# A change to a kernel

A Trainium2 kernel in raw Bass. Each change is traced through the code before it is run; then its result is given, and at the end why.

## The inputs

The reference program's inputs, by name, type and shape:

~~~text
x: float32 [6250, 256]
src: int32 [200000]
dst: int32 [200000]
edge_type_8: int32 [200000]
L0_gnn_W0: float32 [8, 256, 256]
L0_gnn_b0: float32 [256]
L0_gnn_W1: float32 [8, 256, 256]
L0_gnn_b1: float32 [256]
L0_ffn_W_fx: float32 [256, 512]
L0_ffn_b_fx: float32 [512]
L0_ffn_W_x: float32 [256, 512]
L0_ffn_b_x: float32 [512]
L0_ffn_W_slice: float32 [64, 64]
L0_ffn_b_slice: float32 [64]
L0_ffn_W_q: float32 [64, 64]
L0_ffn_W_k: float32 [64, 64]
L0_ffn_W_v: float32 [64, 64]
L0_ffn_W_out: float32 [512, 256]
L0_ffn_b_out: float32 [256]
L0_ffn_temperature: float32 [1, 8, 1, 1]
~~~

## The kernel

This version passes the check below. Parts that the changes do not touch are left out, as marked.

~~~python
from contextlib import ExitStack, contextmanager
import concourse.bass as bass
from concourse import mybir
ALU = mybir.AluOpType
ACT = mybir.ActivationFunctionType
F32 = mybir.dt.float32
I32 = mybir.dt.int32
AX_X = mybir.AxisListType.X
P = 128
OFFSET = 32
STEP = 64
TILES = 16
QUAD = 4
HALVES = 2
LN_EPS = 1e-5
NORM_EPS = 1e-5
class Chain:
    def __init__(self, engine, semaphore):
        self.engine, self.semaphore, self.base, self.steps = engine, semaphore, 0, 0
    def __call__(self, instruction):
        self.steps += 1
        instruction.then_inc(self.semaphore, 1)
        self.engine.wait_ge(self.semaphore, self.base + self.steps)
    @contextmanager
    def loop(self, count, steps):
        base, before = self.base, self.steps
        with self.engine.Fori(0, count) as i:
            self.base, self.steps = base + before + i * steps, 0
            yield i
            assert self.steps == steps, f"{self.steps} steps"
        self.base, self.steps = base, before + count * steps
def build_program(nc, x, src, dst, edge_type, w0, b0, w1, b1, w_fx, b_fx, w_x, b_x, w_slice, b_slice,
# ... lines 33 to 35 left out
    rels = w0.shape[0]
# ... lines 37 to 41 left out
    blocks = -(-(nodes + OFFSET) // P)
    group = TILES * P
    iters = -(-edges // (HALVES * group))
    groups = iters * HALVES
    full_groups = edges // group
# ... lines 47 to 49 left out
    bank = 512
    banks = row // bank
# ... lines 52 to 57 left out
    with ctx:
        def sb(name, shape, dt=F32):
            return ctx.enter_context(nc.sbuf_tensor(name, shape, dt))
        def ps(name):
            return ctx.enter_context(nc.psum_tensor(name, [P, bank], F32))
        def sem(name):
            return ctx.enter_context(nc.semaphore(name))
        table1 = nc.dram_tensor("table1", [blocks * P * rels + rels, dim], F32).ap()
        table2 = nc.dram_tensor("table2", [blocks * P * rels + rels, dim], F32).ap()
        weights_dram = nc.dram_tensor("slice_weights_t", [blocks, P, inner], F32).ap()
        res = sb("res", [P, blocks, dim])
        edge_row = sb("edge_row", [P, (iters + 1) * slots], I32)
        edge_col = sb("edge_col", [P, (iters + 1) * slots])
        edge_dst = sb("edge_dst", [P, (iters + 1) * slots])
        rows_now = sb("rows_now", [P, HALVES, TILES], I32)
        messages = sb("messages", [P, slots, dim])
        onehot = sb("onehot", [P, HALVES, TILES, P])
        w_rel = sb("w_rel", [P, 2, row])
        bias0 = sb("bias0", [P, dim])
        bias1 = sb("bias1", [P, dim])
# ... lines 78 to 80 left out
        iota = sb("iota", [P, HALVES, P])
        group_base_i = sb("group_base_i", [P, groups], I32)
        group_base = sb("group_base", [P, groups])
        valid = sb("valid", [P, blocks])
        h_block = sb("h_block", [P, dim])
        carry = sb("carry", [P, dim])
        x_t = sb("x_t", [P, 2, dim])
        xn = sb("xn", [P, dim])
        stats = sb("stats", [P, 6])
        moments = sb("moments", [P, 2])
        std = sb("std", [P, 1])
        rstd = sb("rstd", [P, 1])
        newton = sb("newton", [P, 1])
        spread = sb("spread", [P, 2])
        worst_row = sb("worst_row", [1, 1])
        flag = sb("flag", [1, 1], I32)
        dst_now = sb("dst_now", [P, TILES])
        zero_tile = sb("zero_tile", [P, dim + 1])
        x2 = sb("x2", [P, dim])
        xn2 = sb("xn2", [P, dim + 1])
        bias_out = sb("bias_out", [P, dim])
        w_fold = sb("w_fold", [P, 2, inner])
        bias_fold = sb("bias_fold", [P, inner])
        temp = sb("temp", [P, heads])
        b_slice_all = sb("b_slice_all", [P, head])
        logits = sb("logits", [P, inner])
        slice_w = sb("slice_w", [P, inner])
        head_max = sb("head_max", [P, heads])
        head_sum = sb("head_sum", [P, heads])
        weights_t = sb("weights_t", [P, inner])
        w_fx_sb = sb("w_fx_sb", [P, 2, inner])
        b_fx_row = sb("b_fx_row", [1, inner])
        w_out_sb = sb("w_out_sb", [P, pairs, dim])
        diag_w = sb("diag_w", [P, 4, P])
        typ_i = messages[:, 0:13, :].rearrange("p a b -> p (a b)").bitcast(I32)
        dst_i = messages[:, 13:26, :].rearrange("p a b -> p (a b)").bitcast(I32)
        b_x_rows = logits[0:pairs, 0:P]
        b_x_t = slice_w[:, 0:pairs]
        w_x_sb = table_out[:, 1, 0:2 * inner].rearrange("p (k n) -> p k n", k=2)
        w_x_t = table_out[:, 1, 2 * inner:4 * inner].rearrange("p (k n) -> p k n", k=2)
        b_x_wide = weights_t[:, :]
        zeros_row = onehot[0:1, :, :, :].rearrange("p a t c -> p (a t c)")[:, 0:row]
        mes = messages[:, :, :].rearrange("p t d -> p (t d)")
        tokens = mes[:, 0:pairs * (dim + 1)].rearrange("p (q n) -> p q n", q=pairs)
        def stage4(n):
            return mes[:, 1100 + n * inner:1100 + (n + 1) * inner]
# ... lines 127 to 132 left out
        out_slots = 4
        w_in = w_rel[:, :, :].rearrange("p k n -> p (k n)")[:, 0:out_slots * inner].rearrange(
            "p (s n) -> p s n", s=out_slots)
        y_out = table_out[:, 1, 0:out_slots * dim].rearrange("p (s n) -> p s n", s=out_slots)
        ps_sum = [ps("ps_sum0"), ps("ps_sum1")]
        ps_tr = ps("ps_tr")
        ps_x = ps("ps_x")
        ps_q = [ps(f"ps_q{c}") for c in range(banks)]
        s_zero_rows = sem("s_zero_rows")
        s_x = [sem("s_x0"), sem("s_x1")]
        s_edges = sem("s_edges")
        s_bias0 = sem("s_bias0")
        s_small = sem("s_small")
        s_late = sem("s_late")
        s_w0 = sem("s_w0")
        s_w1 = sem("s_w1")
        s_wslot = [sem(f"s_wslot{s}") for s in range(out_slots)]
        s_pool_const = sem("s_pool_const")
        s_pads = sem("s_pads")
        s_const = sem("s_const")
        s_zeros = sem("s_zeros")
        s_diag_zero = sem("s_diag_zero")
        s_zero_row_stored = sem("s_zero_row_stored")
        s_fold_pe = sem("s_fold_pe")
        s_fold_dve = sem("s_fold_dve")
        s_pool_lists = sem("s_pool_lists")
        s_lists = sem("s_lists")
        s_spread = sem("s_spread")
        s_spread_pe = sem("s_spread_pe")
        s_flag = sem("s_flag")
        s_var = sem("s_var")
        s_std = sem("s_std")
        s_xn = sem("s_xn")
        s_tr = sem("s_tr")
        s_tr_copied = sem("s_tr_copied")
        s_tab_mm = [sem(f"s_tab_mm{c}") for c in range(banks)]
        s_tab_sum = [sem(f"s_tab_sum{c}") for c in range(banks)]
        s_relu = sem("s_relu")
        s_stored = [sem("s_stored0"), sem("s_stored1")]
        s_rows = [sem("s_rows0"), sem("s_rows1")]
# ... lines 173 to 207 left out
        (E_TT, E_TOK, E_QKV, E_LOGITS, E_ATTN_T, E_OS, E_MIX) = range(1, 8)
        def hold(engine, semaphore):
            engine.sem_inc(semaphore, 1)
        def at(tile, k, width):
            if isinstance(k, int):
                return tile[:, k * width:(k + 1) * width]
            return tile[:, bass.ds(k * width, width)]
        res_flat = res[:, :, :].rearrange("p k d -> p (k d)")
        def res_at(k):
            return at(res_flat, k, dim)
        def table_rows(table, k):
            view = table[0:blocks * P * rels, :].rearrange("(k p r) o -> k p (r o)", p=P, r=rels)
            return view[k] if isinstance(k, int) else view[bass.ds(k, 1)].rearrange("a p n -> (a p) n")
        block = ctx.enter_context(nc.Block())
        @block.sync
        def _(sp):
            sp.sem_inc(s_w_free, 1)
            def load_x_edges(semaphore):
                sp.dma_start(res[OFFSET:P, 0, :], x[0:P - OFFSET, :]).then_inc(semaphore, 16)
                sp.dma_start(res[0:tail_rows, blocks - 1, :], x[nodes - tail_rows:nodes, :]).then_inc(semaphore, 16)
            def load_x(first, last, semaphore):
                view = x[P - OFFSET:nodes - tail_rows, :].rearrange("(k p) d -> p k d", p=P)
                sp.dma_start(res[:, first:last, :], view[:, first - 1:last - 1, :]).then_inc(semaphore, 16)
            def load_w(w, semaphore):
                for k in range(2):
                    sp.dma_start(w_rel[:, k, :].rearrange("p (r o) -> p r o", r=rels),
                                 w[:, k * P:(k + 1) * P, :].rearrange("r p o -> p r o")).then_inc(semaphore, 16)
            def store_table(n, k, slot, table):
                sp.wait_ge(s_relu, (n + 1) * banks)
                sp.dma_start(table_rows(table, k), table_out[:, slot, :]).then_inc(s_stored[slot], 16)
            def store_weights(k):
                sp.wait_ge(s_w_copied, k + 2)
                view = weights_dram[k] if isinstance(k, int) else \
                    weights_dram[bass.ds(k, 1)].rearrange("a p n -> (a p) n")
                sp.dma_start(view, weights_t[:, :]).then_inc(s_w_stored, 16)
                sp.wait_ge(s_w_stored, (k + 1) * 16)
                sp.sem_inc(s_w_free, 1)
            sp.wait_ge(s_zero_rows, 1)
            load_x_edges(s_x[0])
            load_x(1, 5, s_x[0])
            load_w(w0, s_w0)
            sp.dma_start(bias0[:, :], b0.unsqueeze(0).to_broadcast([P, dim])).then_inc(s_bias0, 16)
            load_x(5, blocks - 1, s_x[1])
            sp.wait_ge(s_zeros, 1)
            for table in (table1, table2):
                sp.dma_start(table[blocks * P * rels:, :].rearrange("(a r) o -> a (r o)", a=1),
                             zeros_row).then_inc(s_zero_row_stored, 16)
            for k in range(2):
                store_table(k, k, k, table1)
            sp.wait_ge(s_pads, 1)
            for i, (tile, values) in enumerate(((edge_row, src), (typ_i, edge_type), (dst_i, dst))):
                view = tile[:, 0:groups * TILES].rearrange("p (g t) -> p g t", t=TILES)
                sp.dma_start(view[:, 0:full_groups, :],
                             values[0:full_groups * group].rearrange("(g p t) -> p g t", p=P, t=TILES)
                             ).then_inc(s_edges, 16)
                sp.dma_start(view[0:rest, full_groups, :],
                             values[full_groups * group:edges].rearrange("(p t) -> p t", t=TILES)
                             ).then_inc(s_edges, 16)
            for k in range(2, 4):
                store_table(k, k, k % 2, table1)
            sp.dma_start(b_x_rows, b_x.rearrange("(q p) -> q p", p=P)).then_inc(s_small, 16)
            sp.dma_start(temp[:, :], temperature.rearrange("a h b c -> (a b c) h").to_broadcast([P, heads])
                         ).then_inc(s_small, 16)
            sp.dma_start(b_slice_all[:, :], b_slice.unsqueeze(0).to_broadcast([P, head])).then_inc(s_small, 16)
            sp.dma_start(bias1[:, :], b1.unsqueeze(0).to_broadcast([P, dim])).then_inc(s_small, 16)
            sp.dma_start(bias_out[:, :], b_out.unsqueeze(0).to_broadcast([P, dim])).then_inc(s_small, 16)
            sp.wait_ge(s_diag_zero, 1)
            for n, w in enumerate((w_slice, w_q, w_k, w_v)):
                for a in range(2):
                    sp.dma_start(diag_w[a * head:(a + 1) * head, n, a * head:(a + 1) * head], w
                                 ).then_inc(s_small, 16)
            sp.dma_start(w_fx_sb[:, :, :], w_fx.rearrange("(k p) n -> p k n", p=P)).then_inc(s_late, 16)
            sp.dma_start(b_fx_row[:, :], b_fx.unsqueeze(0)).then_inc(s_late, 16)
            sp.dma_start(w_out_sb[:, :, :], w_out.rearrange("(q p) n -> p q n", p=P)).then_inc(s_late, 16)
            with sp.Fori(2, blocks // 2) as i:
                for s in range(2):
                    store_table(i * 2 + s, i * 2 + s, s, table1)
            sp.wait_ge(s_tab_mm[banks - 1], blocks)
            load_w(w1, s_w1)
            sp.wait_ge(s_stored[1], 16 * (blocks // 2))
            sp.dma_start(w_x_sb, w_x.rearrange("(k p) n -> p k n", p=P)).then_inc(s_small, 16)
            sp.wait_ge(s_flag, 1)
            general = sp.value_load(flag[0:1, 0:1], min_val=0, max_val=1)
            with sp.If(general == 0):
                with sp.Fori(0, iters) as k:
                    store_table(k + blocks, k, 0, table2)
                store_table(2 * blocks - 1, blocks - 1, 0, table2)
                with sp.Fori(0, iters) as k:
                    store_weights(k)
                store_weights(blocks - 1)
            with sp.Else():
                with sp.Fori(0, blocks) as k:
                    store_table(k + blocks, k, 0, table2)
                sp.wait_ge(s_g_clear, 1)
                load_x_edges(s_g_x)
                load_x(1, blocks - 1, s_g_x)
                with sp.Fori(0, blocks) as k:
                    store_weights(k)
            sp.nop()
            def load_weights(k, slot):
                if not isinstance(k, int) or k >= out_slots:
                    sp.wait_ge(s_o_mm, k - (out_slots - 1))
                view = weights_dram[k] if isinstance(k, int) else \
                    weights_dram[bass.ds(k, 1)].rearrange("a p n -> (a p) n")
                sp.dma_start(w_in[:, slot, :], view).then_inc(s_wslot[slot], 16)
            for k in range(out_slots):
                load_weights(k, k)
# ... lines 315 to 320 left out
        def _(pool):
# ... lines 322 to 334 left out
            pool.iota(iota_i[:, 1, STEP:P], pattern=[[1, STEP]], base=0, channel_multiplier=0
                      ).then_inc(s_pool_const, 1)
            pool.iota(group_base_i[:, :], pattern=[[STEP, groups]], base=0, channel_multiplier=0
                      ).then_inc(s_pool_const, 1)
            step = Chain(pool, s_pool_lists)
            real = slice(0, groups * TILES)
            wrap = slice(iters * slots, (iters + 1) * slots)
            pool.wait_ge(s_pool_const, 9)
            step(pool.tensor_copy(group_base[:, :], group_base_i[:, :]))
            pool.wait_ge(s_edges, 16 * 6)
            step(pool.tensor_scalar(edge_row[:, real], edge_row[:, real], rels, OFFSET * rels, ALU.mult, ALU.add))
            step(pool.tensor_tensor(edge_row[:, real], edge_row[:, real], typ_i[:, real], ALU.add))
            step(pool.tensor_scalar(edge_dst[:, real], dst_i[:, real], float(OFFSET), None, ALU.add))
            step(pool.tensor_tensor(edge_col[:, real].rearrange("p (g t) -> p g t", t=TILES),
                                    edge_dst[:, real].rearrange("p (g t) -> p g t", t=TILES),
                                    group_base[:, :].unsqueeze(2).to_broadcast([P, groups, TILES]), ALU.subtract))
            step(pool.tensor_copy(edge_row[:, wrap], edge_row[:, 0:slots]))
            step(pool.tensor_copy(edge_col[:, wrap], edge_col[:, 0:slots]))
            pool.sem_inc(s_lists, 1)
            def gather(table, slot, half, t, semaphore):
                pool.indirect_dma_start(
                    out=messages[:, slot, :], out_offset=None, in_=table,
                    in_offset=bass.IndirectOffsetOnAxis(ap=rows_now[:, half, t:t + 1], axis=0)
                ).then_inc(semaphore, 16)
            def gather_iteration(table, i):
                for h in range(HALVES):
                    pool.wait_ge(s_rows[h], i + 1)
                    for j in range(half_quads):
                        q = h * half_quads + j
                        pool.wait_ge(s_used[q], i + 1)
                        hold(pool, s_held_pool)
                        for t in range(QUAD):
                            gather(table, q * QUAD + t, h, j * QUAD + t, s_gathered[q])
            pool.wait_ge(s_flag, 1)
            general = pool.value_load(flag[0:1, 0:1], min_val=0, max_val=1)
            pool.wait_ge(s_zero_row_stored, 32)
            for s in range(2):
# ... lines 372 to 378 left out
            with pool.Else():
                for layer, table in enumerate((table1, table2)):
                    if layer:
                        pool.wait_ge(s_stored[0], 16 * (blocks // 2 + blocks))
                    with pool.Fori(0, groups) as g:
                        pool.wait_ge(s_g_rows, g + (layer * groups + 1))
                        pool.wait_ge(s_g_mm, (g + layer * groups) * blocks + 1)
                        hold(pool, s_held_pool)
                        for t in range(TILES):
# ... lines 388 to 390 left out
        def _(act):
            act.sem_inc(s_w_copied, 1)
            def root(m):
                act.wait_ge(s_var, m + 1)
                nc.scalar.activation(std[:, :], moments[:, 1:2], ACT.Sqrt).then_inc(s_std, 1)
            def copy_transposed(m, slot):
                act.wait_ge(s_tr, m + 1)
                nc.scalar.activation(x_t[:, slot, :], ps_tr[:, 0:dim], ACT.Copy).then_inc(s_tr_copied, 1)
            def relu(n, c, slot):
                act.wait_ge(s_tab_sum[c], n + 1)
                part = table_out[:, slot, c * bank:(c + 1) * bank]
                nc.scalar.activation(part, part, ACT.Relu).then_inc(s_relu, 1)
            def table_block(k):
                act.wait_ge(s_tab_mm[banks - 1], k + blocks)
                copy_transposed(k + blocks, 0)
                for c in range(banks):
                    relu(k + blocks, c, 0)
            def ffn_block(k):
                root(k + blocks)
                if isinstance(k, int) and k == 0:
                    act.wait_ge(s_tab_mm[banks - 1], 2 * blocks)
                act.wait_ge(s_logits, k + 1)
                copy_transposed(k + 2 * blocks, 0)
                act.wait_ge(s_shifted, k + 1)
                nc.scalar.activation(logits[:, :], logits[:, :], ACT.Exp).then_inc(s_exp, 1)
                act.wait_ge(s_w_tr, k + 2)
                act.wait_ge(s_w_free, k + 1)
                nc.scalar.activation(weights_t[:, :], ps_x[:, :], ACT.Copy).then_inc(s_w_copied, 1)
            root(0)
            copy_transposed(0, 0)
            def table1_block(n, s, last=False):
                if not last:
                    root(n + 1)
                relu(n, 0, s)
                if not last:
                    if not isinstance(n, int) or n:
                        act.wait_ge(s_tab_mm[banks - 1], n)
                    copy_transposed(n + 1, 1 - s)
                for c in range(1, banks):
                    relu(n, c, s)
# ... lines 431 to 436 left out
            table1_block(blocks - 1, 1, last=True)
            act.wait_ge(s_flag, 1)
            general = act.value_load(flag[0:1, 0:1], min_val=0, max_val=1)
            with act.If(general == 0):
                with act.Fori(0, iters) as k:
                    table_block(k)
                table_block(blocks - 1)
                act.wait_ge(s_tab_mm[banks - 1], 2 * blocks)
                with act.Fori(0, iters) as k:
                    ffn_block(k)
                ffn_block(blocks - 1)
            with act.Else():
                with act.Fori(0, blocks) as k:
                    table_block(k)
                act.wait_ge(s_tab_mm[banks - 1], 2 * blocks)
                with act.Fori(0, blocks) as k:
                    ffn_block(k)
            act.nop()
            act.wait_ge(s_c_dve, C_SHIFTED)
            nc.scalar.activation(attn[:, 0:pairs * head], attn[:, 0:pairs * head], ACT.Exp).then_inc(s_c_exp, 1)
            def store_out(k, slot, semaphore):
                act.wait_ge(s_o_sum, k + 1)
                if isinstance(k, int) and k == 0:
                    act.dma_start(out[0:P - OFFSET, :], y_out[OFFSET:P, slot, :]).then_inc(semaphore, 16)
                elif isinstance(k, int) and k == blocks - 1:
                    act.dma_start(out[nodes - tail_rows:nodes, :], y_out[0:tail_rows, slot, :]
                                  ).then_inc(semaphore, 16)
                else:
                    view = out[P - OFFSET:nodes - tail_rows, :].rearrange("(k p) d -> k p d", p=P)
                    view = view[k - 1] if isinstance(k, int) else \
                        view[bass.ds(k - 1, 1)].rearrange("a p d -> (a p) d")
                    act.dma_start(view, y_out[:, slot, :]).then_inc(semaphore, 16)
            for k in range(out_slots):
                store_out(k, k, s_o_stored[k])
# ... lines 471 to 478 left out
        def _(dve):
            vec = nc.vector
            step = Chain(dve, s_dve_a)
            for semaphore in (*s_sum_free, s_g_added):
                dve.sem_inc(semaphore, 1)
            def layer_norm(source, target, m, free):
                step(vec.bn_stats(stats[:, :], source))
                hold(dve, s_held_dve)
                step(vec.bn_aggr(moments[:, :], stats[:, :]))
                vec.tensor_scalar(moments[:, 1:2], moments[:, 1:2], LN_EPS, None, ALU.add).then_inc(s_var, 1)
                dve.wait_ge(s_std, m + 1)
                step(vec.reciprocal(rstd[:, :], std[:, :]))
# ... lines 491 to 497 left out
            LN_STEPS = 6
            def add_bias(n, slot, bias, stores):
                if not isinstance(stores, int) or stores:
                    dve.wait_ge(s_stored[slot], stores * 16)
                for c in range(banks):
                    dve.wait_ge(s_tab_mm[c], n + 1)
                    vec.tensor_tensor(
                        table_out[:, slot, c * bank:(c + 1) * bank].rearrange("p (r o) -> p r o", o=dim),
                        ps_q[c][:, :].rearrange("p (r o) -> p r o", o=dim),
                        bias[:, :].unsqueeze(1).to_broadcast([P, bank // dim, dim]), ALU.add
                    ).then_inc(s_tab_sum[c], 1)
# ... lines 509 to 512 left out
            vec.memset(typ_i[:, pads], 0)
            vec.memset(dst_i[:, pads], STEP * full_groups).then_inc(s_pads, 1)
            vec.memset(onehot[:, :, :, :], 0.0).then_inc(s_zeros, 1)
            vec.memset(diag_w[:, :, :], 0.0).then_inc(s_diag_zero, 1)
# ... lines 517 to 519 left out
            step(vec.tensor_copy(iota[:, :, :], iota_i[:, :, :]))
            dve.wait_ge(s_x[0], 48)
            layer_norm(res_at(0), xn[:, :], 0, lambda: None)
            dve.wait_ge(s_bias0, 16)
            def table1_block(n, slot, stores, last=False):
                if not last:
                    layer_norm(res_at(n + 1), xn[:, :], n + 1,
                               lambda: dve.wait_ge(s_tr, n + 1))
                add_bias(n, slot, bias0, stores)
            for n in range(4):
                table1_block(n, n % 2, n // 2)
            dve.wait_ge(s_x[1], 16)
            with step.loop(blocks // 2 - 3, 2 * LN_STEPS) as i:
                for s in range(2):
                    table1_block(i * 2 + (4 + s), s, i + 2)
            dve.wait_ge(s_lists, 1)
            vec.tensor_reduce(spread[:, 0:1], edge_col[:, 0:groups * TILES], AX_X, ALU.max)
            step(vec.tensor_reduce(spread[:, 1:2], edge_col[:, 0:groups * TILES], AX_X, ALU.min))
            vec.tensor_scalar(spread[:, 0:1], spread[:, 0:1], float(1 - P), None, ALU.add)
            vec.tensor_scalar(spread[:, 1:2], spread[:, 1:2], -1.0, None, ALU.mult).then_inc(s_spread, 1)
            table1_block(blocks - 2, 0, blocks // 2 - 1)
            dve.wait_ge(s_spread_pe, 1)
            step(vec.tensor_reduce(worst_row[:, :], ps_tr[0:1, 0:2 * P], AX_X, ALU.max))
            vec.tensor_scalar(flag[:, :], worst_row[:, :], 0.0, None, ALU.is_gt).then_inc(s_flag, 1)
            table1_block(blocks - 1, 1, blocks // 2 - 1, last=True)
            def prepare(h, i, k):
                at_half = at(edge_col, k * HALVES + h, TILES)
                vec.tensor_copy(rows_now[:, h, :], at(edge_row, k * HALVES + h, TILES)).then_inc(s_rows[h], 1)
                vec.tensor_tensor(onehot[:, h, :, :], iota[:, h, :].unsqueeze(1).to_broadcast([P, TILES, P]),
                                  at_half.unsqueeze(2).to_broadcast([P, TILES, P]), ALU.is_equal
                                  ).then_inc(s_onehot[h], 1)
            dve.wait_ge(s_zero_row_stored, 32)
            for h in range(HALVES):
                prepare(h, 0, 0)
            dve.wait_ge(s_small, 16 * 14)
            step(vec.tensor_scalar(temp[:, :], temp[:, :], 0.1, 5.0, ALU.max, ALU.min))
            step(vec.reciprocal(temp[:, :], temp[:, :]))
            dve.wait_ge(s_fold_pe, 1)
            vec.tensor_copy(w_x_t[:, 0, :], ps_sum[0][:, :])
            vec.tensor_copy(w_x_t[:, 1, :], ps_sum[1][:, :])
            step(vec.tensor_copy(b_x_t, ps_tr[:, 0:pairs]))
            vec.tensor_copy(b_x_wide.rearrange("p (q n) -> p q n", q=pairs),
                            b_x_t.unsqueeze(2).to_broadcast([P, pairs, P])).then_inc(s_fold_dve, 1)
            dve.wait_ge(s_fold_pe, 2)
            inv_temp = temp[:, :].unsqueeze(2).to_broadcast([P, heads, head])
            for k, source in enumerate((ps_q[0], ps_q[1])):
                vec.tensor_tensor(w_fold[:, k, :].rearrange("p (h g) -> p h g", h=heads),
                                  source[:, :].rearrange("p (h g) -> p h g", h=heads), inv_temp, ALU.mult)
            fold_heads = bias_fold[:, :].rearrange("p (h g) -> p h g", h=heads)
            step(vec.tensor_tensor(fold_heads, ps_q[2][:, :].rearrange("p (h g) -> p h g", h=heads),
                                   b_slice_all[:, :].unsqueeze(1).to_broadcast([P, heads, head]), ALU.add))
            vec.tensor_tensor(fold_heads, fold_heads, inv_temp, ALU.mult).then_inc(s_fold_dve, 1)
            def norm_block(k, last_sums):
                dve.wait_ge(s_tokens, k + 1)
                dve.wait_ge(s_w_tr, k + 1)
                if last_sums is None:
                    step(vec.tensor_copy(x2[:, :], res_at(k)))
                else:
                    step(vec.tensor_tensor(x2[:, :], res_at(k), last_sums, ALU.add))
                step(vec.tensor_tensor(res_at(k), x2[:, :], bias_out[:, :], ALU.add))
                step(vec.tensor_copy(xn2[:, dim:dim + 1], at(valid, k, 1)))
                layer_norm(x2[:, :], xn2[:, 0:dim], k + blocks, lambda: None)
            def softmax_block(k):
# ... lines 583 to 586 left out
                vec.tensor_tensor(by_head, by_head, head_max[:, :].unsqueeze(2).to_broadcast([P, heads, head]),
                                  ALU.subtract).then_inc(s_shifted, 1)
                dve.wait_ge(s_exp, k + 1)
                step(vec.tensor_reduce(head_sum[:, :], by_head, AX_X, ALU.add))
# ... lines 591 to 594 left out
            SOFTMAX_STEPS = 7 + LN_STEPS
            dve.wait_ge(s_flag, 1)
            general = dve.value_load(flag[0:1, 0:1], min_val=0, max_val=1)
            with dve.If(general == 0):
                step = Chain(dve, s_dve_f)
                def combine_first(i, k):
                    last = half_quads - 1
                    dve.wait_ge(s_used[last], i + 2)
                    step(vec.tensor_tensor(h_block[:, :], ps_sum[0][:, 0:dim], carry[:, :], ALU.add))
                    dve.sem_inc(s_sum_free[0], 1)
                    prepare(0, i + 1, k + 1)
                def combine_second(i, k):
                    dve.wait_ge(s_used[quads - 1], i + 2)
                    step(vec.tensor_tensor(h_block[STEP:P, :], h_block[STEP:P, :], ps_sum[1][STEP:P, 0:dim],
                                           ALU.add))
                    step(vec.tensor_copy(carry[0:STEP, :], ps_sum[1][0:STEP, 0:dim]))
                    dve.sem_inc(s_sum_free[1], 1)
                    prepare(1, i + 1, k + 1)
                COMBINE_STEPS = 3
# ... lines 614 to 635 left out
            with dve.Else():
                step = Chain(dve, s_dve_g)
                for layer in range(2):
# ... lines 639 to 646 left out
                    with step.loop(groups, 1 + 3 * blocks) as g:
                        done = (g + layer * groups) * blocks
                        dve.wait_ge(s_g_mm, done + 1)
                        vec.tensor_copy(rows_now[:, 0, :], at(edge_row, g, TILES)).then_inc(s_g_rows, 1)
                        step(vec.tensor_copy(dst_now[:, :], at(edge_dst, g, TILES)))
                        hold(dve, s_held_dve)
# ... lines 653 to 673 left out
            def done():
                dve.sem_inc(s_c_dve, 1)
            def two(tile, a, width):
                return tile.rearrange("p (q n) -> p q n", q=pairs)[a * head:(a + 1) * head, :,
                                                                   a * width:a * width + head]
# ... lines 679 to 729 left out
            def add_residual(k, slot, uses):
                if not isinstance(uses, int) or uses:
                    dve.wait_ge(s_o_stored[slot], uses * 16)
                dve.wait_ge(s_o_mm, k + 1)
                vec.tensor_tensor(y_out[:, slot, :], ps_q[slot][:, 0:dim], res_at(k), ALU.add
                                  ).then_inc(s_o_sum, 1)
# ... lines 736 to 743 left out
        def _(pe):
            mm = nc.tensor.matmul
            for semaphore in (*s_used, s_g_mm, s_logits, s_tokens, s_w_tr):
                pe.sem_inc(semaphore, 1)
            def transpose_into(target, source, size=P):
                return nc.tensor.transpose(target, source, ident[0:size, 0:size])
            def transpose_block(source, m):
                if not isinstance(m, int) or m:
                    pe.wait_ge(s_tr_copied, m)
                for k in range(2):
                    last = transpose_into(ps_tr[:, k * P:(k + 1) * P], source[:, k * P:(k + 1) * P])
                last.then_inc(s_tr, 1)
            def table_bank(n, c, slot):
                if not isinstance(n, int) or n:
                    pe.wait_ge(s_tab_sum[c], n)
                for k in range(2):
                    last = mm(ps_q[c][:, :], x_t[:, slot, k * P:(k + 1) * P],
                              w_rel[:, k, c * bank:(c + 1) * bank], start=(k == 0), stop=(k == 1))
                last.then_inc(s_tab_mm[c], 1)
            pe.wait_ge(s_pool_const, 9)
            pe.wait_ge(s_xn, 1)
            transpose_block(xn, 0)
            pe.wait_ge(s_w0, 32)
            def table1_block(n, s, last=False):
                pe.wait_ge(s_tr_copied, n + 1)
                for c in range(2):
                    table_bank(n, c, s)
                if not last:
                    pe.wait_ge(s_xn, n + 2)
                    transpose_block(xn, n + 1)
                for c in range(2, banks):
                    table_bank(n, c, s)
            for n in range(2):
                table1_block(n, n)
            with pe.Fori(1, blocks // 2 - 1) as i:
                for s in range(2):
                    table1_block(i * 2 + s, s)
            table1_block(blocks - 2, 0)
            pe.wait_ge(s_spread, 1)
            pe.wait_ge(s_tr_copied, blocks)
            for n in range(2):
                last = transpose_into(ps_tr[0:1, n * P:(n + 1) * P], spread[:, n:n + 1])
            last.then_inc(s_spread_pe, 1)
            table1_block(blocks - 1, 1, last=True)
            pe.wait_ge(s_flag, 1)
            pe.wait_ge(s_small, 16 * 14)
            for k in range(2):
                for q in range(pairs):
                    transpose_into(ps_sum[k][:, q * P:(q + 1) * P], w_x_sb[:, k, q * P:(q + 1) * P])
            transpose_into(ps_tr[:, 0:pairs], b_x_rows, pairs).then_inc(s_fold_pe, 1)
            pe.wait_ge(s_fold_dve, 1)
            for k in range(2):
                for q in range(pairs):
                    mm(ps_q[k][:, q * P:(q + 1) * P], w_x_t[:, k, q * P:(q + 1) * P], diag_w[:, 0, :],
                       start=True, stop=True)
            for q in range(pairs):
                last = mm(ps_q[2][:, q * P:(q + 1) * P], b_x_wide[:, q * P:(q + 1) * P], diag_w[:, 0, :],
                          start=True, stop=True)
            last.then_inc(s_fold_pe, 1)
            pe.wait_ge(s_fold_dve, 2)
            general = pe.value_load(flag[0:1, 0:1], min_val=0, max_val=1)
            def sum_half(h, i, between=lambda: None):
                pe.wait_ge(s_onehot[h], i + 1)
                pe.wait_ge(s_sum_free[h], i + 1)
                for j in range(half_quads):
                    if j == half_quads - 1:
                        between()
                    q = h * half_quads + j
                    pe.wait_ge(s_gathered[q], (i + 1) * (16 * QUAD))
                    for u in range(QUAD):
                        t = j * QUAD + u
                        last = mm(ps_sum[h][:, 0:dim], onehot[:, h, t, :], messages[:, h * TILES + t, :],
                                  start=(t == 0), stop=(t == TILES - 1))
                    last.then_inc(s_used[q], 1)
            def table2_block(k):
                pe.wait_ge(s_h, k + 1)
                transpose_block(h_block, k + blocks)
                pe.wait_ge(s_tr_copied, k + (blocks + 1))
                for c in range(banks):
                    table_bank(k + blocks, c, 0)
            def clear_tokens():
                for q in range(pairs):
                    pe.wait_ge(s_tab_sum[q], 2 * blocks)
                    mm(ps_q[q][:, 0:dim + 1], zero_tile[:, 0:P], zero_tile[:, 0:dim + 1], start=True, stop=False)
            def transpose_norm(k):
                pe.wait_ge(s_xn, k + (blocks + 1))
                transpose_block(xn2, k + 2 * blocks)
            def slice_logits(k):
                pe.wait_ge(s_tr_copied, k + (2 * blocks + 1))
                pe.wait_ge(s_w_copied, k + 1)
                for c in range(2):
                    last = mm(ps_x[:, :], x_t[:, 0, c * P:(c + 1) * P], w_fold[:, c, :],
                              start=(c == 0), stop=(c == 1))
                last.then_inc(s_logits, 1)
            def use_weights(k, last_block=False):
                pe.wait_ge(s_slice_w, k + 1)
                for q in range(pairs):
                    last = mm(ps_q[q][:, 0:dim + 1], slice_w[:, q * P:(q + 1) * P], xn2[:, :],
                              start=False, stop=last_block)
                last.then_inc(s_tokens, 1)
                for q in range(pairs):
                    last = transpose_into(ps_x[:, q * P:(q + 1) * P], slice_w[:, q * P:(q + 1) * P])
                last.then_inc(s_w_tr, 1)
            def softmax_block(k, last_block=False):
                transpose_norm(k)
                slice_logits(k)
                use_weights(k, last_block)
            pe.wait_ge(s_w1, 32)
            pe.wait_ge(s_zeros, 2)
            with pe.If(general == 0):
                with pe.Fori(0, iters) as k:
                    for h in range(HALVES):
                        sum_half(h, k)
                    table2_block(k)
                table2_block(blocks - 1)
                clear_tokens()
                for h in range(HALVES):
                    sum_half(h, iters)
                with pe.Fori(0, iters - 1) as k:
                    sum_half(0, k + (iters + 1), lambda: transpose_norm(k))
                    slice_logits(k)
# ... lines 865 to 868 left out
            with pe.Else():
                for layer in range(2):
                    with pe.Fori(0, groups) as g:
                        for j in range(half_quads):
                            pe.wait_ge(s_g_gathered[j], (g + (layer * groups + 1)) * (16 * QUAD))
                        hold(pe, s_held_pe)
                        with pe.Fori(0, blocks) as w:
# ... lines 876 to 890 left out
            pe.nop()
            def part(tile, q):
                return tile[:, q * P:(q + 1) * P]
            pe.wait_ge(s_c_dve, C_TOKENS)
# ... lines 895 to 933 left out
            def output_block(k, slot, uses):
                pe.wait_ge(s_wslot[slot], (uses + 1) * 16)
                if not isinstance(k, int) or k >= out_slots:
                    pe.wait_ge(s_o_sum, k - (out_slots - 1))
                for q in range(pairs):
                    last = mm(ps_q[slot][:, 0:dim], w_in[:, slot, q * P:(q + 1) * P], mix[:, q, :],
                              start=(q == 0), stop=(q == pairs - 1))
                last.then_inc(s_o_mm, 1)
# ... lines 942 to 948 left out
_INS = ['x', 'src', 'dst', 'edge_type_8', 'L0_gnn_W0', 'L0_gnn_b0', 'L0_gnn_W1', 'L0_gnn_b1', 'L0_ffn_W_fx',
        'L0_ffn_b_fx', 'L0_ffn_W_x', 'L0_ffn_b_x', 'L0_ffn_W_slice', 'L0_ffn_b_slice', 'L0_ffn_W_q', 'L0_ffn_W_k',
        'L0_ffn_W_v', 'L0_ffn_W_out', 'L0_ffn_b_out', 'L0_ffn_temperature']
def kernel(**inputs):
# ... lines 953 to 958 left out
    for name in _INS:
        a = _np.ascontiguousarray(inputs[name])
        arrays[f"in_{name}"] = a
        args.append(nc.dram_tensor(f"in_{name}", a.shape, _mybir.dt.from_np(a.dtype), kind="ExternalInput").ap())
    out = nc.dram_tensor("out_0", inputs['x'].shape, _mybir.dt.float32, kind="ExternalOutput").ap()
# ... lines 964 to 967 left out
~~~

## The check

Each version is built for the chip and then run in the instruction-level simulator with its race detector on. The run must end, and the outputs must be finite and agree with the reference within bounds. A version can fail by a data race, a semaphore race, a deadlock, NaN or inf, wrong values, a read of memory that it has not written, or a refusal by the build. The simulator fills memory that was never written with NaN and refuses most reads of bytes that still belong to an earlier tile.

## Change 1, to the kernel above

~~~diff
--- before.py
+++ after.py
@@ -5,6 +5,7 @@
 ACT = mybir.ActivationFunctionType
 F32 = mybir.dt.float32
 I32 = mybir.dt.int32
+AX_ALL = mybir.AxisListType.XYZWC
 AX_X = mybir.AxisListType.X
 P = 128
 OFFSET = 32
@@ -91,8 +92,7 @@
         std = sb("std", [P, 1])
         rstd = sb("rstd", [P, 1])
         newton = sb("newton", [P, 1])
-        spread = sb("spread", [P, 2])
-        worst_row = sb("worst_row", [1, 1])
+        worst = sb("worst", [1, 1])
         flag = sb("flag", [1, 1], I32)
         dst_now = sb("dst_now", [P, TILES])
         zero_tile = sb("zero_tile", [P, dim + 1])
@@ -113,6 +113,7 @@
         w_out_sb = sb("w_out_sb", [P, pairs, dim])
         diag_w = sb("diag_w", [P, 4, P])
         typ_i = messages[:, 0:13, :].rearrange("p a b -> p (a b)").bitcast(I32)
+        distance = messages[:, 0:13, :].rearrange("p a b -> p (a b)")
         dst_i = messages[:, 13:26, :].rearrange("p a b -> p (a b)").bitcast(I32)
         b_x_rows = logits[0:pairs, 0:P]
         b_x_t = slice_w[:, 0:pairs]
@@ -139,12 +140,12 @@
         ps_x = ps("ps_x")
         ps_q = [ps(f"ps_q{c}") for c in range(banks)]
         s_zero_rows = sem("s_zero_rows")
-        s_x = [sem("s_x0"), sem("s_x1")]
+        s_x = [sem("s_x0"), sem("s_x1"), sem("s_x2")]
         s_edges = sem("s_edges")
         s_bias0 = sem("s_bias0")
         s_small = sem("s_small")
         s_late = sem("s_late")
-        s_w0 = sem("s_w0")
+        s_w0 = [sem(f"s_w0_{c}") for c in range(banks)]
         s_w1 = sem("s_w1")
         s_wslot = [sem(f"s_wslot{s}") for s in range(out_slots)]
         s_pool_const = sem("s_pool_const")
@@ -156,9 +157,6 @@
         s_fold_pe = sem("s_fold_pe")
         s_fold_dve = sem("s_fold_dve")
         s_pool_lists = sem("s_pool_lists")
-        s_lists = sem("s_lists")
-        s_spread = sem("s_spread")
-        s_spread_pe = sem("s_spread_pe")
         s_flag = sem("s_flag")
         s_var = sem("s_var")
         s_std = sem("s_std")
@@ -228,10 +226,13 @@
             def load_x(first, last, semaphore):
                 view = x[P - OFFSET:nodes - tail_rows, :].rearrange("(k p) d -> p k d", p=P)
                 sp.dma_start(res[:, first:last, :], view[:, first - 1:last - 1, :]).then_inc(semaphore, 16)
-            def load_w(w, semaphore):
-                for k in range(2):
-                    sp.dma_start(w_rel[:, k, :].rearrange("p (r o) -> p r o", r=rels),
-                                 w[:, k * P:(k + 1) * P, :].rearrange("r p o -> p r o")).then_inc(semaphore, 16)
+            def load_w(w, semaphores):
+                part = rels // banks
+                for c in range(banks):
+                    for k in range(2):
+                        sp.dma_start(w_rel[:, k, c * bank:(c + 1) * bank].rearrange("p (r o) -> p r o", r=part),
+                                     w[c * part:(c + 1) * part, k * P:(k + 1) * P, :].rearrange("r p o -> p r o")
+                                     ).then_inc(semaphores[c], 16)
             def store_table(n, k, slot, table):
                 sp.wait_ge(s_relu, (n + 1) * banks)
                 sp.dma_start(table_rows(table, k), table_out[:, slot, :]).then_inc(s_stored[slot], 16)
@@ -247,24 +248,30 @@
             load_x(1, 5, s_x[0])
             load_w(w0, s_w0)
             sp.dma_start(bias0[:, :], b0.unsqueeze(0).to_broadcast([P, dim])).then_inc(s_bias0, 16)
-            load_x(5, blocks - 1, s_x[1])
+            load_x(5, 13, s_x[1])
             sp.wait_ge(s_zeros, 1)
             for table in (table1, table2):
                 sp.dma_start(table[blocks * P * rels:, :].rearrange("(a r) o -> a (r o)", a=1),
                              zeros_row).then_inc(s_zero_row_stored, 16)
-            for k in range(2):
-                store_table(k, k, k, table1)
+            def load_edges(tile, values, first, last):
+                view = tile[:, 0:groups * TILES].rearrange("p (g t) -> p g t", t=TILES)
+                sp.dma_start(view[:, first:last, :],
+                             values[first * group:last * group].rearrange("(g p t) -> p g t", p=P, t=TILES)
+                             ).then_inc(s_edges, 16)
+            store_table(0, 0, 0, table1)
+            load_x(13, blocks - 1, s_x[2])
+            store_table(1, 1, 1, table1)
             sp.wait_ge(s_pads, 1)
-            for i, (tile, values) in enumerate(((edge_row, src), (typ_i, edge_type), (dst_i, dst))):
+            k = 2
+            for tile, values in ((edge_row, src), (typ_i, edge_type), (dst_i, dst)):
                 view = tile[:, 0:groups * TILES].rearrange("p (g t) -> p g t", t=TILES)
-                sp.dma_start(view[:, 0:full_groups, :],
-                             values[0:full_groups * group].rearrange("(g p t) -> p g t", p=P, t=TILES)
-                             ).then_inc(s_edges, 16)
                 sp.dma_start(view[0:rest, full_groups, :],
                              values[full_groups * group:edges].rearrange("(p t) -> p t", t=TILES)
                              ).then_inc(s_edges, 16)
-            for k in range(2, 4):
-                store_table(k, k, k % 2, table1)
+                for first, last in ((0, full_groups // 2), (full_groups // 2, full_groups)):
+                    store_table(k, k, k % 2, table1)
+                    load_edges(tile, values, first, last)
+                    k += 1
             sp.dma_start(b_x_rows, b_x.rearrange("(q p) -> q p", p=P)).then_inc(s_small, 16)
             sp.dma_start(temp[:, :], temperature.rearrange("a h b c -> (a b c) h").to_broadcast([P, heads])
                          ).then_inc(s_small, 16)
@@ -279,11 +286,11 @@
             sp.dma_start(w_fx_sb[:, :, :], w_fx.rearrange("(k p) n -> p k n", p=P)).then_inc(s_late, 16)
             sp.dma_start(b_fx_row[:, :], b_fx.unsqueeze(0)).then_inc(s_late, 16)
             sp.dma_start(w_out_sb[:, :, :], w_out.rearrange("(q p) n -> p q n", p=P)).then_inc(s_late, 16)
-            with sp.Fori(2, blocks // 2) as i:
+            with sp.Fori(k // 2, blocks // 2) as i:
                 for s in range(2):
                     store_table(i * 2 + s, i * 2 + s, s, table1)
             sp.wait_ge(s_tab_mm[banks - 1], blocks)
-            load_w(w1, s_w1)
+            load_w(w1, [s_w1] * banks)
             sp.wait_ge(s_stored[1], 16 * (blocks // 2))
             sp.dma_start(w_x_sb, w_x.rearrange("(k p) n -> p k n", p=P)).then_inc(s_small, 16)
             sp.wait_ge(s_flag, 1)
@@ -341,7 +348,7 @@
             wrap = slice(iters * slots, (iters + 1) * slots)
             pool.wait_ge(s_pool_const, 9)
             step(pool.tensor_copy(group_base[:, :], group_base_i[:, :]))
-            pool.wait_ge(s_edges, 16 * 6)
+            pool.wait_ge(s_edges, 16 * 9)
             step(pool.tensor_scalar(edge_row[:, real], edge_row[:, real], rels, OFFSET * rels, ALU.mult, ALU.add))
             step(pool.tensor_tensor(edge_row[:, real], edge_row[:, real], typ_i[:, real], ALU.add))
             step(pool.tensor_scalar(edge_dst[:, real], dst_i[:, real], float(OFFSET), None, ALU.add))
@@ -350,7 +357,10 @@
                                     group_base[:, :].unsqueeze(2).to_broadcast([P, groups, TILES]), ALU.subtract))
             step(pool.tensor_copy(edge_row[:, wrap], edge_row[:, 0:slots]))
             step(pool.tensor_copy(edge_col[:, wrap], edge_col[:, 0:slots]))
-            pool.sem_inc(s_lists, 1)
+            step(pool.tensor_scalar(distance[:, real], edge_col[:, real], (P - 1) / 2, None, ALU.subtract))
+            step(pool.tensor_reduce(worst[:, :], distance[:, real], AX_ALL, ALU.abs_max))
+            step(pool.tensor_scalar(flag[:, :], worst[:, :], (P - 1) / 2, None, ALU.is_gt))
+            pool.sem_inc(s_flag, 1)
             def gather(table, slot, half, t, semaphore):
                 pool.indirect_dma_start(
                     out=messages[:, slot, :], out_offset=None, in_=table,
@@ -529,18 +539,13 @@
             for n in range(4):
                 table1_block(n, n % 2, n // 2)
             dve.wait_ge(s_x[1], 16)
-            with step.loop(blocks // 2 - 3, 2 * LN_STEPS) as i:
+            for n in range(4, 12):
+                table1_block(n, n % 2, n // 2)
+            dve.wait_ge(s_x[2], 16)
+            with step.loop(blocks // 2 - 7, 2 * LN_STEPS) as i:
                 for s in range(2):
-                    table1_block(i * 2 + (4 + s), s, i + 2)
-            dve.wait_ge(s_lists, 1)
-            vec.tensor_reduce(spread[:, 0:1], edge_col[:, 0:groups * TILES], AX_X, ALU.max)
-            step(vec.tensor_reduce(spread[:, 1:2], edge_col[:, 0:groups * TILES], AX_X, ALU.min))
-            vec.tensor_scalar(spread[:, 0:1], spread[:, 0:1], float(1 - P), None, ALU.add)
-            vec.tensor_scalar(spread[:, 1:2], spread[:, 1:2], -1.0, None, ALU.mult).then_inc(s_spread, 1)
+                    table1_block(i * 2 + (12 + s), s, i + 6)
             table1_block(blocks - 2, 0, blocks // 2 - 1)
-            dve.wait_ge(s_spread_pe, 1)
-            step(vec.tensor_reduce(worst_row[:, :], ps_tr[0:1, 0:2 * P], AX_X, ALU.max))
-            vec.tensor_scalar(flag[:, :], worst_row[:, :], 0.0, None, ALU.is_gt).then_inc(s_flag, 1)
             table1_block(blocks - 1, 1, blocks // 2 - 1, last=True)
             def prepare(h, i, k):
                 at_half = at(edge_col, k * HALVES + h, TILES)
@@ -548,6 +553,7 @@
                 vec.tensor_tensor(onehot[:, h, :, :], iota[:, h, :].unsqueeze(1).to_broadcast([P, TILES, P]),
                                   at_half.unsqueeze(2).to_broadcast([P, TILES, P]), ALU.is_equal
                                   ).then_inc(s_onehot[h], 1)
+            dve.wait_ge(s_flag, 1)
             dve.wait_ge(s_zero_row_stored, 32)
             for h in range(HALVES):
                 prepare(h, 0, 0)
@@ -763,15 +769,18 @@
             pe.wait_ge(s_pool_const, 9)
             pe.wait_ge(s_xn, 1)
             transpose_block(xn, 0)
-            pe.wait_ge(s_w0, 32)
             def table1_block(n, s, last=False):
                 pe.wait_ge(s_tr_copied, n + 1)
                 for c in range(2):
+                    if isinstance(n, int) and n == 0:
+                        pe.wait_ge(s_w0[c], 32)
                     table_bank(n, c, s)
                 if not last:
                     pe.wait_ge(s_xn, n + 2)
                     transpose_block(xn, n + 1)
                 for c in range(2, banks):
+                    if isinstance(n, int) and n == 0:
+                        pe.wait_ge(s_w0[c], 32)
                     table_bank(n, c, s)
             for n in range(2):
                 table1_block(n, n)
@@ -779,13 +788,7 @@
                 for s in range(2):
                     table1_block(i * 2 + s, s)
             table1_block(blocks - 2, 0)
-            pe.wait_ge(s_spread, 1)
-            pe.wait_ge(s_tr_copied, blocks)
-            for n in range(2):
-                last = transpose_into(ps_tr[0:1, n * P:(n + 1) * P], spread[:, n:n + 1])
-            last.then_inc(s_spread_pe, 1)
             table1_block(blocks - 1, 1, last=True)
-            pe.wait_ge(s_flag, 1)
             pe.wait_ge(s_small, 16 * 14)
             for k in range(2):
                 for q in range(pairs):
@@ -801,6 +804,7 @@
                           start=True, stop=True)
             last.then_inc(s_fold_pe, 1)
             pe.wait_ge(s_fold_dve, 2)
+            pe.wait_ge(s_flag, 1)
             general = pe.value_load(flag[0:1, 0:1], min_val=0, max_val=1)
             def sum_half(h, i, between=lambda: None):
                 pe.wait_ge(s_onehot[h], i + 1)
@@ -848,7 +852,7 @@
                 transpose_norm(k)
                 slice_logits(k)
                 use_weights(k, last_block)
-            pe.wait_ge(s_w1, 32)
+            pe.wait_ge(s_w1, 32 * banks)
             pe.wait_ge(s_zeros, 2)
             with pe.If(general == 0):
                 with pe.Fori(0, iters) as k:
~~~

### Trace

1. The diff, hunk by hunk.
 - `AX_ALL` is a new axis constant.
 - `spread` [P,2] goes, and `worst` [1,1] replaces `worst_row`.
 - `distance` is an F32 view of `messages[:, 0:13, :]`, the bytes of `typ_i`.
 - `s_x` gains a third semaphore, `s_w0` becomes a list per bank, and `s_lists`, `s_spread`, `s_spread_pe` go.
 - `load_w` is split by bank and by k.
 - `load_x(5, blocks - 1)` is split at 13. Edge loads become three per list, interleaved with table stores 2 to 7. The store loop starts at `k // 2`.
 - `load_w(w1, [s_w1] * banks)`.
 - Pool waits for `16 * 9`, then computes `distance`, `worst`, `flag` and raises `s_flag`.
 - DVE unrolls n = 4..11, waits for `s_x[2]`, shortens its loop, drops the spread code, and waits for `s_flag` before `prepare`.
 - PE waits for `s_w0[c]` per bank, drops the spread transposes, and moves its `s_flag` wait to just before `value_load`; the `s_w1` wait becomes `32 * banks`.

2. Weight load shapes. `bias0` is [P, dim], `ps_tr[:, 0:dim]` holds two P-wide halves, so dim = 256. PSUM has 8 banks, and the tensors are 2 + 1 + 1 + `banks`, so banks is at most 4. With `row = rels * dim` suggested by `"p (r o)"`, and `in_edge_type_8` naming 8 relations, row = 2048 and banks = 4. Then `part = 2`, and each destination slice is 512 = 2 * 256 columns. For c = 3, relations 6:8 fill columns 1536:2048. Together the eight DMAs cover the old two exactly.

3. Weight semaphores. Each `s_w0[c]` receives 2 * 16 = 32, and PE waits for 32 before `table_bank(0, c, 0)`, for c = 0, 1 in the first loop and 2, 3 in the second. The guard `isinstance(n, int) and n == 0` holds on the first call, `table1_block(0, 0)`. Later blocks follow on the same queue. `s_w1` gets 8 * 16 = 128 = 32 * 4. Each wait is for the full total, so no partial mix of DMA increments can satisfy it.

4. Does DVE read `res` before its load? `s_x[0]` is still 48 (two edges plus rows 1..4).
 - n = 3 normalises `res_at(4)`, covered.
 - n = 4 reads 5 after `s_x[1]`; n = 11 reads 12, the last row of `load_x(5, 13)`.
 - n = 12 reads 13 after `s_x[2]`.
 - The last middle row read is blocks - 2, inside 13:blocks - 1; blocks - 1 came with the edges.
The ranges meet with no gap.

5. DVE loop counts. Trips are blocks//2 - 7, with n = 2i + 12 + s, ending at 2(blocks//2 - 8) + 13 = blocks - 3 for even blocks. The old loop ended at 2(blocks//2 - 4) + 5 = blocks - 3. Store counts: at n = 12 the argument is 0 + 6 = 12 // 2. Each trip makes two `layer_norm` calls, 2 * `LN_STEPS`. The body of `layer_norm` is partly left out but is not altered.

6. Could the new SP order deadlock? SP does store 0, `load_x(13..)`, store 1, the `s_pads` wait, then three rounds of two stores: k = 2..7, leaving k = 8. `sp.Fori(4, blocks // 2)` resumes at block 8. Slots are k % 2, so `s_stored` counts remain n//2 + 1. `load_x(13..)` needs only store 0, whose four Relus follow DVE's block 0, long before the `s_x[2]` wait. DVE's n = 2 needs store 0 issued; n = 8 needs store 6. Stores 2..7 depend only on tables, and edge loads on no later event. `s_pads` and `s_zeros` come from DVE's start-up memsets. No cycle is found.

7. Edge lists. For each list the remainder DMA plus two halves give 3, hence 9 in all, matching `16 * 9`. The halves are 0:full_groups//2 and full_groups//2:full_groups, disjoint in SBUF. All follow `s_pads`, so the padding memsets precede them.

8. Does `distance` destroy live data? It overwrites `typ_i`, last read by `tensor_tensor(edge_row, edge_row, typ_i)`, an earlier `step`. Chain attaches the increment to the instruction and waits for it, which the Trainium skill asks for between Pool cores exchanging partitions; the cross-partition reduce after `distance` has that wait. `dst_i` sits in slots 13:26, untouched. Gathers into `messages` are issued by Pool itself after its `s_flag` wait, by which point the reduce has completed. `distance[:, real]` is as wide as `typ_i[:, real]`, and written fully before it is read.

9. Is the flag the same? Old: max - 127 > 0 or -min > 0. New: max |col - 63.5| > 63.5, that is col > 127 or col < 0. Columns are small integers, so the halves are exact in fp32. Both cover `groups * TILES` columns. `abs_max` over signed inputs gives the magnitude maximum.

10. Operand legality on Pool. All operands are SBUF: `distance`, `edge_col`, `worst`, `flag`. The Trainium skill states that GPSIMD is the engine for partition reductions, with a measured `tensor_reduce` along that axis. Whether the builder takes `abs_max` with `XYZWC` is not settled by a printed line; this remains a residual doubt. The I32 flag from `is_gt` has the same types as before, on another engine.

11. Who loses ordering with `s_lists` gone? `pool.sem_inc(s_flag, 1)` runs after the last Chain wait, so the lists, `worst` and `flag` have all landed. DVE now waits for `s_flag` before `prepare` reads `edge_col` and `edge_row`. The other readers of `flag` (SP, ACT, PE, Pool) each keep a wait. There is one increment, so no ambiguity.

12. Does PE's moved wait expose a bank? The old `s_flag` wait protected DVE's read of `ps_tr[0:1, 0:2P]`, and that read is gone. The fold's transposes write `ps_sum` and `ps_tr`. The last transposed block, blocks - 1, was copied by ACT: `table1_block(blocks - 1)` waits for `s_tr_copied` of blocks. `ps_sum` has no earlier printed user. Fold inputs are covered by `s_small` at 14 * 16: 5 + 8 + 1 = 14, including `w_x_sb`, which itself waits for the slot 1 stores.

13. Fold matmuls into `ps_q[0..2]` follow `s_fold_dve` 1, raised by DVE after its last `add_bias` for `table1`. DVE reaches that point after `s_flag`, which Pool raises without needing PE's fold. No ring of waits forms.

14. Weighing: no fault was found. The riskiest access is Pool's write of `distance` over `typ_i` and the later gathers over it; the Chain waits and Pool's own `s_flag` wait close it. The remaining doubt is the builder's acceptance of the all-axis `abs_max` reduce. The forecast is a pass.

Verdict before the run: it passes the check (chance of passing: 82 in 100).

### Result

The version passed the check.

## Why change 1 passed

A near version failed with a data race:

~~~text
RaceCondition: Single-core race (core 0)
READ(edge_row) without proper synchronization with prior op WRITE(edge_row) which is Pool instruction #17, but this READ is only synchronized with Pool instructions through #14.
Prior Instruction I-330 :  PL TensorTensor wait:S[s_pool_lists]>=2 out=[dt.int32@edge_row_set:[[1600, 128], [1, 1568]]] in=[dt.int32@edge_row_set:[[1600, 128], [1, 1568]], dt.int32@messages_set:[[8192, 128], [1, 1568]]] op=AluOpType.add  update:S[s_pool_lists]++1
Current Instruction I-1532 : DVE TensorCopy wait:S[s_zero_row_stored]>=32 out=[dt.int32@rows_now_set:[[32, 128], [1, 16]]] in=[dt.int32@edge_row_set:[[1600, 128], [1, 16]]]  update:S[s_rows0]++1
~~~

From that version to this one:

~~~diff
--- before.py
+++ after.py
@@ -554,4 +554,5 @@
                                   at_half.unsqueeze(2).to_broadcast([P, TILES, P]), ALU.is_equal
                                   ).then_inc(s_onehot[h], 1)
+            dve.wait_ge(s_flag, 1)
             dve.wait_ge(s_zero_row_stored, 32)
             for h in range(HALVES):
~~~

The weak place is DVE's first `prepare(h, 0, 0)`, which copies from `edge_row` and compares `edge_col`, both finished by Pool. In the kernel before change 1, `dve.wait_ge(s_lists, 1)` stood earlier on the DVE queue, ahead of the spread reductions, and Pool raised `s_lists` only after its last list step. Change 1 deletes that semaphore.

The replacement is `dve.wait_ge(s_flag, 1)` just before the `s_zero_row_stored` wait. Pool reaches `pool.sem_inc(s_flag, 1)` only after each Chain step has been waited for, so the lists, `worst` and `flag` are all complete.

The near version differs by that line alone. Its message names Pool's I-330, the `TensorTensor` add that writes `edge_row`, and DVE's I-1532, the `TensorCopy` into `rows_now`. I-1532 waits only on `s_zero_row_stored`, which counts DMA stores of the zero rows and says nothing about Pool's lists. The message says DVE was synchronized with Pool only through #14, while the write is #17. The printed `dve.wait_ge(s_flag, 1)` before `value_load` comes after this read, so it is too late.

The deciding rule comes from the code and the message; the Trainium skill's architecture page agrees that engines run in parallel and synchronize only through semaphores.

On a chip. No chip run of this version is shown, and a pass in the simulator leaves that open.

The trace in hindsight. The forecast was right. Step 11 decided it: it paired the removal of `s_lists` with DVE's new `s_flag` wait before `prepare` reads the lists, which is what the near version lacked. The recounts hold: nine edge DMAs, 14 increments of `s_small`, 128 on `s_w1`, and blocks - 3 as the last looped block. Step 10 left open whether the all-axis `abs_max` reduce is accepted; the pass settles that for this build and simulator. Step 5 left the body of `layer_norm` unread, and step 2 inferred 4 banks from the name `in_edge_type_8` and the PSUM limit.

To carry over. When a change moves a computation to another engine and deletes its semaphore, find every later read on the old consumer's queue that the deleted wait also covered, and check that a new wait stands before the first of them.
